# A change to a kernel

A Trainium2 kernel in raw Bass. Each change is traced through the code before it is run; then its result is given, and at the end why.

## The inputs

From the reference program:

~~~python
kernel_name = 'mk_conv_preact_d2_conv_nhwc192_93ac73'
~~~

The reference program's inputs, by name, type and shape:

~~~text
x: float32 [32, 56, 56, 192]
L0_conv_qkv_weight: float32 [576, 192]
L0_conv_qkv_bias: float32 [576]
L0_conv_proj_weight: float32 [192, 192]
L0_conv_proj_bias: float32 [192]
L0_conv_rel_bias_table: float32 [169, 6]
L1_conv_Wv: float32 [192, 192]
L1_conv_Wa: float32 [192, 486]
L1_conv_ba: float32 [486]
L1_conv_Wp: float32 [192, 192]
L1_conv_bp: float32 [192]
~~~

## The kernel

This version passes the check below. Parts that the changes do not touch are left out, as marked.

~~~python
from contextlib import ExitStack
import numpy as np
import concourse.bass as bass
from concourse import mybir
F32 = mybir.dt.float32
ALU = mybir.AluOpType
ACT = mybir.ActivationFunctionType
AX = mybir.AxisListType
B, H, W, C = 32, 56, 56, 192
HEADS, HD = 6, 32
WIN, SHIFT = 7, 3
NTOK = WIN * WIN
NWIN = H // WIN
ROW = NWIN * NTOK
CH = 96
NC = C // CH
HC = HEADS // NC
# ... lines 18 to 20 left out
PADW = 64
PAIRS = NWIN // 2
QSCALE = HD ** -0.5
LOGIT = HC * NTOK
K = 3
KK = K * K
HN = H // 2
HALF = HN // 2
SX = 32
IP = 32
RAS = 60
XT = 2 * HALF + 1
TC = K * XT
AH = HC * KK * KK
BN = 6
STAT_STEPS = 16 + 2 + 4 + 3
def at(eng, sem, value):
    if isinstance(value, int) and value <= 0:
        return
    eng.wait_ge(sem, value)
def past(eng, sem, value):
    at(eng, sem, value + 1)
def start_at_one(eng, *sems):
    for s in sems:
        eng.sem_inc(s, 1)
class Stats:
    def __init__(self, sb, sem, tag, psum, gmat, x_row, passed):
# ... lines 48 to 51 left out
        self.norm = sb("norm_" + tag, [CH, 2, 2, NC])
# ... lines 53 to 55 left out
        self.passed = passed
        self.step = sem("stat_step_" + tag)
        self.mm = sem("stat_mm_" + tag)
        self.psum, self.gmat, self.x_row = psum, gmat, x_row
    def rows(self, dve, i, rows):
        for row in rows:
            for c in range(NC):
                out = self.bn[:, c, bass.ds(row, 1), :].rearrange("p a n -> p (a n)")
                dve.bn_stats(out, self.x_row(i, row, c)).then_inc(self.step, 1)
    def aggregate(self, dve, i):
        dve.wait_ge(self.step, i * STAT_STEPS + 16)
        dve.sem_inc(self.passed, 1)
        for c in range(NC):
            dve.bn_aggr(self.mv[:, c, :], self.bn[:, c, :, :].rearrange("p a b -> p (a b)")) \
                .then_inc(self.step, 1)
    def mean_mm(self, pe, i):
        pe.wait_ge(self.step, i * STAT_STEPS + 18)
        pe.matmul(self.psum[:, 0:NC], self.gmat[:, :], self.mv[:, :, 0], start=True, stop=True) \
            .then_inc(self.mm, 1)
    def spread(self, dve, i):
        dve.wait_ge(self.mm, 2 * i + 1)
        dve.tensor_tensor(self.dev[:, :], self.mv[:, :, 0], self.psum[:, 0:NC], ALU.subtract) \
            .then_inc(self.step, 1)
        dve.tensor_copy(self.gmean[:, :], self.psum[:, 0:NC]).then_inc(self.step, 1)
        dve.wait_ge(self.step, i * STAT_STEPS + 20)
        dve.tensor_tensor(self.dev[:, :], self.dev[:, :], self.dev[:, :], ALU.mult) \
            .then_inc(self.step, 1)
        dve.wait_ge(self.step, i * STAT_STEPS + 21)
        dve.tensor_tensor(self.dev[:, :], self.dev[:, :], self.mv[:, :, 1], ALU.add) \
            .then_inc(self.step, 1)
    def var_mm(self, pe, i):
        pe.wait_ge(self.step, i * STAT_STEPS + 22)
        pe.matmul(self.psum[:, 0:NC], self.gmat[:, :], self.dev[:, :], start=True, stop=True) \
            .then_inc(self.mm, 1)
    def variance(self, dve, i):
        dve.wait_ge(self.mm, 2 * i + 2)
        dve.tensor_scalar(self.var[:, :], self.psum[:, 0:NC], GN_EPS, None, ALU.add).then_inc(self.step, 1)
    def root(self, act, i):
        act.wait_ge(self.step, i * STAT_STEPS + 23)
        act.activation(self.std[:, :], self.var[:, :], ACT.Sqrt).then_inc(self.rooted, 1)
    def affine(self, dve, i):
        scale = self.norm[:, bass.ds(i % 2, 1), 0, :].rearrange("p a c -> p (a c)")
        bias = self.norm[:, bass.ds(i % 2, 1), 1, :].rearrange("p a c -> p (a c)")
        dve.wait_ge(self.rooted, i + 1)
        dve.reciprocal(scale, self.std[:, :]).then_inc(self.step, 1)
        dve.wait_ge(self.step, i * STAT_STEPS + 24)
        dve.scalar_tensor_tensor(out=bias, in0=self.gmean[:, :], scalar=-1.0, in1=scale,
                                 op0=ALU.mult, op1=ALU.mult).then_inc(self.step, 1)
    def affine_of(self, i, c):
        return (self.norm[:, bass.ds(i % 2, 1), 0, c], self.norm[:, bass.ds(i % 2, 1), 1, c])
def window_layer(nc, x_in, x1, mv1, w_qkv, b_qk, b_v, w_proj, b_proj, rel, mask, gmat_d, kmask_d, ident_d):
    with ExitStack() as ctx:
        def sb(name, shape):
            return ctx.enter_context(nc.sbuf_tensor(name, shape, F32))
        def sem(name):
            return ctx.enter_context(nc.semaphore(name))
        bank = [ctx.enter_context(nc.psum_tensor(f"l0_bank{i}", [128, 512], F32)) for i in range(8)]
        QK, VB, PT, OB = bank[0:2], bank[2], bank[5:7], bank[7]
        SB = bank[3:5]
        x = sb("x", [CH, 2 * NWIN, NC, ROW])
# ... lines 116 to 122 left out
        kmask = sb("kmask", [CH, HC])
        ident = sb("ident", [128, 128])
        rel_sb = sb("rel_sb", [128, HEADS, NTOK])
        mask_sb = sb("mask_sb", [128, 2, PAIRS, NTOK])
        bias = sb("bias", [128, 2, PAIRS, HEADS, NTOK])
        xn = sb("xn", [CH, 2, NC, NWIN, PADW])
        q = sb("q", [CH, 2, NC, NWIN, PADW])
        kbd = sb("kbd", [CH, 2, NC, HC, ROW])
        vbd = sb("vbd", [128, 2, NWIN, 3, 2 * HD])
        logit = sb("logit", [128, PAIRS, HEADS, NTOK])
        prob = sb("prob", [128, 2, PAIRS, HEADS, PADW])
        top = sb("top", [128, PAIRS * HEADS])
        total = sb("total", [128, PAIRS * HEADS])
# ... lines 136 to 141 stand in the diff
        bias_ready = sem("bias_ready")
        x_loaded = sem("x_loaded")
        x_stored = sem("x_stored")
        xn_ready = sem("xn_ready")
        q_raw, q_ready = sem("q_raw"), sem("q_ready")
        k_raw, k_ready = sem("k_raw"), sem("k_ready")
        v_raw, v_ready = sem("v_raw"), sem("v_ready")
        s_raw, s_biased = sem("s_raw"), sem("s_biased")
        top_ready, centred = sem("top_ready"), sem("centred")
        exp_ready, total_ready, rtotal_ready = sem("exp_ready"), sem("total_ready"), sem("rtotal_ready")
# ... lines 152 to 156 left out
        measured, summed_up = sem("measured"), sem("summed_up")
        NCONST = 11
        stats = Stats(sb, sem, "l0", OB[0:CH, :], gmat,
                      lambda i, row, c: x[:, bass.ds((i * NWIN + row) % (2 * NWIN), 1), c, :]
                      .rearrange("p a n -> p (a n)"), sem("passed"))
        def x_row(r, c):
            return x[:, bass.ds(r % (2 * NWIN), 1), c, :].rearrange("p a (w n) -> p (a w) n", n=NTOK)
        def act_norm(act, r, i, s):
            at(act, stats.step, (i + 1) * STAT_STEPS)
            at(act, v_raw, 2 * (r - 1))
            for c in range(NC):
                scale, shift = stats.affine_of(i, c)
                act.activation(xn[:, s, c, :, 0:NTOK], x_row(r, c), ACT.Identity, bias=shift,
                               scale=scale).then_inc(xn_ready, 1)
        def pe_qk(pe, r, s, which):
            pe.wait_ge(xn_ready, 2 * (r + 1))
            for c in range(NC):
# ... lines 174 to 177 left out
                for kc in range(NC):
                    mm = pe.matmul(QK[c][0:CH, 0:ROW], wqkv[:, kc, which * C + c * CH:which * C + (c + 1) * CH],
                                   xn[:, s, kc, :, 0:NTOK], start=(kc == 0), stop=(kc == NC - 1))
                mm.then_inc(k_raw if which else q_raw, 1)
        def act_q(act, r, s):
            past(act, s_raw, 2 * (r - 1))
            for c in range(NC):
                act.wait_ge(q_raw, 2 * r + c + 1)
                act.activation(q[:, s, c, :, 0:NTOK],
                               QK[c][0:CH, 0:ROW].rearrange("p (w n) -> p w n", n=NTOK), ACT.Identity,
                               bias=bqs[:, c:c + 1], scale=QSCALE).then_inc(q_ready, 1)
        def dve_k(dve, r, s):
            past(dve, s_raw, 2 * (r - 1))
            for c in range(NC):
                dve.wait_ge(k_raw, 2 * r + c + 1)
                dve.scalar_tensor_tensor(
# ... lines 194 to 197 left out
                    op0=ALU.add, op1=ALU.mult).then_inc(k_ready, 1)
        def pe_v(pe, r, s, half):
            at(pe, v_ready, 2 * r + half)
            for p in range(2):
                for kc in range(NC):
                    mm = pe.matmul(VB[:, p * C:(p + 1) * C],
# ... lines 204 to 206 left out
            mm.then_inc(v_raw, 1)
        def dve_v(dve, r, s, half):
            past(dve, pv_done, 4 * (r - 1))
            dve.wait_ge(v_raw, 2 * r + half + 1)
            for w in range(2):
                for odd in range(2):
                    src = VB[64 * w:64 * w + 64, 0:2 * C].rearrange(
# ... lines 214 to 218 left out
        def pe_logits(pe, r, s, half):
            pe.wait_ge(k_ready, 2 * (r + 1))
            at(pe, s_biased, 2 * r + half)
            for p in range(2):
                for w in range(2):
                    win = 4 * half + 2 * p + w
                    for c in range(NC):
                        mm = pe.matmul(SB[p][64 * w:64 * w + 64, c * LOGIT:(c + 1) * LOGIT],
# ... lines 227 to 229 left out
            mm.then_inc(s_raw, 1)
        def dve_bias(dve, r, half, last_row):
            past(dve, s_raw, 2 * r + half + 1)
            at(dve, exp_ready, r)
            for p in range(2):
                add = dve.tensor_tensor(
# ... lines 236 to 238 left out
            add.then_inc(s_biased, 1)
        def dve_centre(dve, r):
            rows = logit[:, :, :, :].rearrange("p a h m -> p (a h) m")
            dve.wait_ge(s_biased, 2 * (r + 1))
            dve.tensor_reduce(top[:, :], rows, AX.X, ALU.max).then_inc(top_ready, 1)
            dve.wait_ge(top_ready, r + 1)
            dve.tensor_tensor(rows, rows, top[:, :].unsqueeze(2).broadcast_to([128, PAIRS * HEADS, NTOK]),
                              ALU.subtract).then_inc(centred, 1)
        def act_exp(act, r, s):
            act.wait_ge(centred, r + 1)
            past(act, pt_raw, 4 * (r - 1))
            act.activation(prob[:, s, :, :, 0:NTOK].rearrange("p a h m -> p (a h) m"),
                           logit[:, :, :, :].rearrange("p a h m -> p (a h) m"), ACT.Exp) \
                .then_inc(exp_ready, 1)
        def dve_total(dve, r, s):
            dve.wait_ge(exp_ready, r + 1)
            at(dve, prob_ready, r)
            dve.tensor_reduce(total[:, :], prob[:, s, :, :, 0:NTOK].rearrange("p a h m -> p (a h) m"),
                              AX.X, ALU.add).then_inc(total_ready, 1)
            dve.wait_ge(total_ready, r + 1)
            dve.reciprocal(rtotal[:, :], total[:, :]).then_inc(rtotal_ready, 1)
        def pool_scale(pool, r, s):
            pool.wait_ge(rtotal_ready, r + 1)
            pr = prob[:, s, :, :, 0:NTOK].rearrange("p a h m -> p (a h) m")
            pool.tensor_tensor(pr, pr, rtotal[:, :].unsqueeze(2).broadcast_to([128, PAIRS * HEADS, NTOK]),
                               ALU.mult).then_inc(prob_ready, 1)
        def pe_turn(pe, r, s, p):
# ... lines 266 to 268 left out
            for hp in range(3):
                mm = pe.transpose(PT[p % 2][:, hp * 128:(hp + 1) * 128],
                                  prob[:, s, p, 2 * hp:2 * hp + 2, :].rearrange("p h m -> p (h m)"),
                                  ident[:, :])
            mm.then_inc(pt_raw, 1)
        def pe_attend(pe, r, s, p):
# ... lines 275 to 279 left out
            for w in range(2):
                col = (2 * (p % 2) + w) * NTOK
                for hp in range(3):
                    rows = 64 * (hp % 2)
                    cols = col + (hp // 2) * (ROW // 2)
                    mm = pe.matmul(OB[rows:rows + 64, cols:cols + NTOK], vbd[:, s, 2 * p + w, hp, :],
                                   pt[:, p % 2, hp, 64 * w:64 * w + NTOK], start=True, stop=True)
            mm.then_inc(pv_done, 1)
        def act_turned(act, r, p):
            past(act, pt_raw, 4 * r + p + 1)
            past(act, pv_done, 4 * r + max(p - 1, 0))
            act.activation(pt[:, p % 2, :, :].rearrange("p h n -> p (h n)"), PT[p % 2][:, 0:384],
                           ACT.Copy).then_inc(pt_ready, 1)
        def act_outputs(act, r, s, half):
            past(act, pv_done, 4 * r + 2 * half + 2)
            lo, hi = half * (ROW // 2), (half + 1) * (ROW // 2)
            act.activation(o[:, s, 0, lo:hi], OB[:, 0:ROW // 2], ACT.Identity, bias=bv[:, 0:1])
            act.activation(o[0:64, s, 1, lo:hi], OB[0:64, ROW // 2:ROW], ACT.Identity,
                           bias=bv[0:64, 1:2]).then_inc(o_ready, 1)
        def pe_proj(pe, r, s, k_after):
            past(pe, o_ready, 2 * (r + 1))
            for c in range(NC):
                if k_after:
                    pe.wait_ge(k_ready, 2 * (r + 1) + c + 1)
                else:
                    past(pe, res_done, 2 * r)
                pe.matmul(QK[c][0:CH, 0:ROW], wp_sb[:, 0, c * CH:(c + 1) * CH], o[:, s, 0, :],
                          start=True, stop=False)
                pe.matmul(QK[c][0:CH, 0:ROW], wp_sb[0:64, 1, c * CH:(c + 1) * CH], o[0:64, s, 1, :],
                          start=False, stop=True).then_inc(proj_raw, 1)
        def dve_residual(dve, r):
            for c in range(NC):
                dve.wait_ge(proj_raw, 2 * r + c + 1)
                row = x[:, bass.ds(r % (2 * NWIN), 1), c, :].rearrange("p a n -> p (a n)")
                dve.scalar_tensor_tensor(out=row, in0=QK[c][0:CH, 0:ROW], scalar=bp[:, c:c + 1], in1=row,
# ... lines 315 to 321 stand in the diff
                    .then_inc(measured, 1)
        def dve_sum_up(dve, i):
# ... lines 324 to 331 stand in the diff
                pe_qk(pe, r + 1, 1 - s, 1)
            if statistics is not None:
                stats.mean_mm(pe, statistics)
            if front:
                pe_v(pe, r + 1, 1 - s, 0)
            if attend:
                pe_turn(pe, r, s, 0)
            if front:
                pe_logits(pe, r + 1, 1 - s, 0)
            if attend:
                pe_turn(pe, r, s, 1)
                if statistics is not None:
                    stats.var_mm(pe, statistics)
                    pe.wait_ge(stats.step, statistics * STAT_STEPS + 23)
# ... lines 346 to 394 left out
        def _(sp):
            for src, dst in ((w_qkv, wqkv[:, :, :]), (w_proj[0:128, :], wp_sb[:, 0, :]),
# ... lines 397 to 399 left out
                sp.dma_start(dst, src).then_inc(consts, 16)
            def load(i, slot):
                sp.dma_start(x[:, slot * NWIN:(slot + 1) * NWIN, :, :].rearrange("p a c n -> p (a c n)"),
                             x_in[bass.ds(i, 1), :, :].rearrange("a p n -> (a p) n")).then_inc(x_loaded, 16)
            def store(i, slot):
# ... lines 405 to 408 left out
                sp.wait_ge(x_stored, 16 * (i + 1))
            load(0, 0)
            sp.wait_ge(x_loaded, 16)
            load(1, 1)
            with sp.Fori(0, B // 2 - 1) as pair:
                for slot in range(2):
                    store(2 * pair + slot, slot)
                    sp.wait_ge(x_loaded, 16 * (2 * pair + slot + 2))
                    sp.wait_ge(measured, 2 * NWIN * (2 * pair + slot + 1))
# ... lines 418 to 438 left out
        def _(dve):
            dve.wait_ge(consts, 16 * NCONST)
            dve.tensor_scalar(bqs[:, :], bqk[:, 0:NC], QSCALE, None, ALU.mult).then_inc(bias_ready, 1)
            for last_row in range(2):
                for p in range(PAIRS):
                    dve.tensor_tensor(bias[:, last_row, p, :, :], rel_sb[:, :, :],
                                      mask_sb[:, last_row, p, :].unsqueeze(1)
                                      .broadcast_to([128, HEADS, NTOK]), ALU.add).then_inc(bias_ready, 1)
            dve.wait_ge(bias_ready, 9)
            dve.wait_ge(zeroed, 4)
            dve.wait_ge(x_loaded, 16)
# ... lines 450 to 455 left out
            def image(i, last):
                def pair(j0, step_rows=0, last_pair=False):
                    for k in range(2):
# ... lines 459 to 462 left out
                        if step_rows is not None and not last:
                            dve.wait_ge(x_loaded, 16 * (i + 2))
                            first = step_rows + 2 * k
# ... lines 466 to 477 left out
        def _(act):
            act.wait_ge(zeroed, 4)
            act.wait_ge(bias_ready, 9)
            act.wait_ge(x_loaded, 16)
# ... lines 482 to 484 left out
            def image(i, last):
# ... lines 486 to 493 left out
                if not last:
                    act.wait_ge(x_loaded, 16 * (i + 2))
# ... lines 496 to 500 left out
        def _(pe):
            pe.wait_ge(consts, 16 * NCONST)
            pe.wait_ge(zeroed, 4)
            stats.mean_mm(pe, 0)
            stats.var_mm(pe, 0)
            pe_step(pe, -1, 1, attend=False)
            def image(i, last):
                def pair(j0, last_pair=False):
                    for k in range(2):
                        pe_step(pe, i * NWIN + j0 + k, k, front=not (last and last_pair and k == 1),
                                statistics=i + 1 if last_pair and k == 0 and not last else None)
# ... lines 512 to 517 left out
def outlook_layer(nc, x1, mv, out, w_v, w_a, b_a, w_proj, b_proj, gmat_d):
    with ExitStack() as ctx:
        def sb(name, shape):
            return ctx.enter_context(nc.sbuf_tensor(name, shape, F32))
        def sem(name):
            return ctx.enter_context(nc.semaphore(name))
        bank = [ctx.enter_context(nc.psum_tensor(f"l1_bank{i}", [128, 512], F32)) for i in range(8)]
        OB, VB = bank[0:6], bank[6:8]
        IB = 5
        bank_rows = [range(i, min(i + IB, HN)) for i in range(0, HN, IB)]
# ... lines 528 to 534 stand in the diff
        rows = sb("rows", [CH, SLOTS, NC, ROW])
        wv = sb("wv", [CH, NC, C])
        wa = sb("wa", [CH, NC, 2 * AH])
        ba = sb("ba", [128, AH])
        wp_sb = sb("wp1", [CH, NC, C])
        bp = sb("bp1", [CH, NC])
        gmat = sb("gmat1", [CH, CH])
        norm = sb("norm1", [CH, 2, B, NC])
        xn = sb("xn1", [CH, 2, NC, 2, RAS, SX])
        y = sb("y", [CH, NC, RAS, RAS])
        rowsum = sb("rowsum", [CH, HALF, 2 * HALF])
        pooled = sb("pooled", [CH, NC, HALF, 2, IP])
        a = sb("a", [128, HALF, AH])
        top = sb("top1", [128, 1, HALF * KK])
        rtotal = sb("rtotal1", [128, HC, HALF * KK])
        z = sb("z", [CH, TC * SX])
        t = sb("t", [CH, TSLOTS, TC * IP])
        v = sb("v", [CH, HN, CH])
        o = sb("o1", [CH, HN, TC])
        consts, zeroed, passed = sem("consts1"), sem("zeroed1"), sem("passed1")
        normed = sem("normed")
# ... lines 556 to 562 stand in the diff
        total_ready, rtotal_ready = sem("total1_ready"), sem("rtotal1_ready")
        a_scaled, a_ready = sem("a_scaled"), sem("a_ready")
        z_begun, z_ready, t_ready = sem("z_begun"), sem("z_ready"), sem("t_ready")
        v_raw, v_ready = sem("v1_raw"), sem("v1_ready")
        o_raw, o_ready = sem("o1_raw"), sem("o1_ready")
# ... lines 568 to 573 stand in the diff
        STATS_PSUM = VB[0][0:CH, 0:B * NC]
        def flat(s):
            return s.rearrange("p i c -> p (i c)")
        def pe_norms(pe):
            pe.matmul(STATS_PSUM, gmat[:, :], flat(mv[:, :, :, 0]), start=True, stop=True).then_inc(normed, 1)
            pe.wait_ge(normed, 5)
            pe.matmul(STATS_PSUM, gmat[:, :], flat(mv[:, :, :, 0]), start=True, stop=True).then_inc(normed, 1)
            pe.wait_ge(normed, 7)
        def dve_norms(dve):
            dve.wait_ge(normed, 1)
            dve.tensor_tensor(flat(mv[:, :, :, 0]), flat(mv[:, :, :, 0]), STATS_PSUM, ALU.subtract) \
                .then_inc(normed, 1)
            dve.tensor_copy(flat(norm[:, 1, :, :]), STATS_PSUM).then_inc(normed, 1)
            dve.wait_ge(normed, 3)
            dve.tensor_tensor(flat(mv[:, :, :, 0]), flat(mv[:, :, :, 0]), flat(mv[:, :, :, 0]), ALU.mult) \
                .then_inc(normed, 1)
            dve.wait_ge(normed, 4)
            dve.tensor_tensor(flat(mv[:, :, :, 0]), flat(mv[:, :, :, 0]), flat(mv[:, :, :, 1]), ALU.add) \
                .then_inc(normed, 1)
            dve.wait_ge(normed, 6)
            dve.tensor_scalar(flat(mv[:, :, :, 0]), STATS_PSUM, GN_EPS, None, ALU.add).then_inc(normed, 1)
            scale, bias = flat(norm[:, 0, :, :]), flat(norm[:, 1, :, :])
            dve.wait_ge(normed, 8)
            dve.reciprocal(scale, flat(mv[:, :, :, 0])).then_inc(normed, 1)
# ... lines 598 to 622 stand in the diff
                                 xn[:, s, c, 1, SHIFT + 1:RAS, SX - SHIFT:SX]).then_inc(xn_ready, 1)
                pool.tensor_copy(xn[:, s, c, 1, SHIFT + 1:RAS, 0:SHIFT + 1],
                                 xn[:, s, c, 0, SHIFT + 1:RAS, 2 * HALF:SX]).then_inc(xn_ready, 1)
            pool.wait_ge(xn_ready, 6 * i + 4)
            pool.sem_inc(passed, 1)
            for c in range(NC):
                pool.tensor_copy(xn[:, s, c, :, 1:SHIFT + 1, :], xn[:, s, c, :, H + 1:RAS, :]) \
                    .then_inc(xn_ready, 1)
        def dve_pool(dve, i, s):
            dve.wait_ge(xn_ready, 6 * (i + 1))
            for n in range(POOLS):
                c, f, i0 = n // 4, n // 2 % 2, HALF * (n % 2)
                at(dve, pooled_ready, POOLS * i + n)
                r0, r1 = 1 + 2 * i0, 1 + 2 * (i0 + HALF)
                dve.tensor_tensor(rowsum[:, :, :], xn[:, s, c, f, r0:r1:2, 1:2 * HALF + 1],
                                  xn[:, s, c, f, r0 + 1:r1 + 1:2, 1:2 * HALF + 1], ALU.add) \
                    .then_inc(rowsum_ready, 1)
                dve.wait_ge(rowsum_ready, POOLS * i + n + 1)
                pair = rowsum[:, :, :].rearrange("p i (j b) -> p i j b", b=2)
                dve.tensor_tensor(pooled[:, c, :, f, i0:i0 + HALF].rearrange("p j i -> p i j"),
# ... lines 643 to 678 stand in the diff
            act.wait_ge(a_centred, HC * i + h + 1)
            act.activation(part(h), part(h), ACT.Exp, scale=QSCALE).then_inc(a_exp, 1)
        def dve_total(dve, i, h):
            dve.wait_ge(a_exp, HC * i + h + 1)
            at(dve, a_scaled, HC * i)
            dve.tensor_reduce(rtotal[:, h, :].rearrange("P (j p) -> P j p", p=KK), part(h), AX.X, ALU.add) \
                .then_inc(total_ready, 1)
# ... lines 686 to 702 stand in the diff
            pool.tensor_tensor(left, left, right, ALU.add).then_inc(a_ready, 1)
        def act_spread(act, i, hs):
            g, h = hs // HC, hs % HC
            act.wait_ge(a_ready, HC * i + h + 1)
            at(act, t_ready, NH * i + hs)
            for p0, p1 in ((0, 2 * K), (2 * K, KK)):
                if p0:
                    act.wait_ge(z_begun, K * (NH * i + hs + 1))
                for qy in range(K):
# ... lines 712 to 718 stand in the diff
            dve.wait_ge(z_ready, K * (NH * i + hs + 1))
            past(dve, o_raw, NB * (NG * i + (hs - TSLOTS) // HC + 1))
# ... lines 721 to 729 stand in the diff
                        mm = pe.matmul(VB[kb % 2][0:CH, k * CH:(k + 1) * CH],
                                       xn[:, s, kc, f, 2 * row:2 * row + K, :].rearrange("p r x -> p (r x)"),
                                       wv[:, kc, c * CH:(c + 1) * CH], start=(kc == 0), stop=(kc == NC - 1))
                mm.then_inc(v_raw, 1)
        def act_values(act, i, g, kb):
            past(act, v_raw, NB * (NG * i + g) + kb + 1)
            r = bank_rows[kb]
            act.activation(v[:, r.start:r.stop, :].rearrange("p i d -> p (i d)"),
                           VB[kb % 2][0:CH, 0:len(r) * CH], ACT.Copy).then_inc(v_ready, 1)
        def pe_heads(pe, i, g):
            pe.wait_ge(t_ready, NH * i + HC * (g + 1))
            if g == 0:
                past(pe, res_done, 2 * NWIN * i)
            for kb in range(NB):
                pe.wait_ge(v_ready, NB * (NG * i + g) + kb + 1)
                if g > 0:
                    pe.wait_ge(o_ready, NB * (NG * i + g - 1) + kb + 1)
                for k, row in enumerate(bank_rows[kb]):
                    for h in range(HC):
                        turned = t[:, (HC * g + h) % TSLOTS, :].rearrange("p (n i) -> p n i", i=IP)
                        mm = pe.matmul(OB[kb][32 * h:32 * h + 32, k * TC:(k + 1) * TC],
                                       v[:, row, HD * h:HD * (h + 1)], turned[:, :, row],
                                       start=True, stop=True)
                mm.then_inc(o_raw, 1)
        def act_outputs(act, i, g, kb):
            past(act, o_raw, NB * (NG * i + g) + kb + 1)
            past(act, folded, FOLDS * i + FOLDED[g])
            r = bank_rows[kb]
            act.activation(o[:, r.start:r.stop, :].rearrange("p i n -> p (i n)"),
                           OB[kb][0:CH, 0:len(r) * TC], ACT.Copy).then_inc(o_ready, 1)
        def pool_fold(pool, i, g):
            c, f = g // 2, g % 2
            pool.wait_ge(o_ready, NB * (NG * i + g + 1))
            if g == 0:
                past(pool, proj_raw, 2 * NWIN * i)
            pool.sem_inc(passed, 1)
# ... lines 766 to 770 left out
            for n, (py, x0, x1_, add) in enumerate(steps):
# ... lines 772 to 774 left out
                src = out[:, i0:HN, x0:x1_, py]
                if add:
                    past(pool, folded, FOLDS * i + FOLDED[g] + n)
                    pool.tensor_tensor(dst, dst, src, ALU.add).then_inc(folded, 1)
                else:
                    pool.tensor_copy(dst, src).then_inc(folded, 1)
        def pool_wrap_y(pool, i):
            past(pool, folded, FOLDS * (i + 1))
            pool.sem_inc(passed, 1)
            for c in range(NC):
                pool.tensor_copy(y[:, c, 1:H + 1, W + 1:RAS], y[:, c, 1:H + 1, 1:SHIFT + 1]).then_inc(y_ready, 1)
            pool.wait_ge(y_ready, 4 * i + 2)
            pool.sem_inc(passed, 1)
            for c in range(NC):
                pool.tensor_copy(y[:, c, H + 1:RAS, 1:RAS], y[:, c, 1:SHIFT + 1, 1:RAS]).then_inc(y_ready, 1)
        def proj_bank(row, c):
            return OB[2 * (row % 3) + c][0:CH, 0:ROW]
        def pe_proj(pe, i):
            pe.wait_ge(y_ready, 4 * (i + 1))
            for row in range(NWIN):
                if row >= 3:
                    past(pe, res_done, 2 * (NWIN * i + row - 2))
                first = WIN * row + SHIFT + 1
                for c in range(NC):
                    for kc in range(NC):
                        mm = pe.matmul(proj_bank(row, c), wp_sb[:, kc, c * CH:(c + 1) * CH],
# ... lines 801 to 803 left out
                    mm.then_inc(proj_raw, 1)
        def dve_residual(dve, i, row):
            dve.wait_ge(res_loaded[row % SLOTS], 16 * (ops * i + row // SLOTS + 1))
            for c in range(NC):
                past(dve, proj_raw, 2 * (NWIN * i + row) + c + 1)
                r = rows[:, row % SLOTS, c, :]
                dve.scalar_tensor_tensor(out=r, in0=proj_bank(row, c), scalar=bp[:, c:c + 1], in1=r,
                                         op0=ALU.add, op1=ALU.add).then_inc(res_done, 1)
        block = ctx.enter_context(nc.Block())
        def images(engine, image):
            with engine.Fori(0, B // 2 - 1) as pair:
# ... lines 815 to 819 left out
        def _(sp):
            for src, dst in ((w_v, wv[:, :, :]), (w_a, wa[:, :, :]), (w_proj, wp_sb[:, :, :]),
                             (b_proj, bp[:, :]), (gmat_d, gmat[:, :]),
                             (b_a[0:1, :].broadcast_to([64, AH]), ba[0:64, :]),
                             (b_a[1:2, :].broadcast_to([64, AH]), ba[64:128, :])):
                sp.dma_start(dst, src).then_inc(consts, 16)
            def dram_row(dram, i, row):
                return dram[bass.ds(i, 1), :, NC * ROW * row:NC * ROW * (row + 1)].rearrange("a p n -> (a p) n")
            def ring(row):
                return rows[:, row % SLOTS, :, :].rearrange("p c n -> p (c n)")
            def load_for_norm(i):
                for row in range(NWIN):
# ... lines 832 to 838 stand in the diff
            def wait_stored(i, row):
                past(sp, out_stored[row % SLOTS], 16 * (ops * i + row // SLOTS + 1))
            def image(i, s, last):
                if not last:
                    load_for_norm(i + 1)
                for row in range(SLOTS):
# ... lines 845 to 851 stand in the diff
                    sp.dma_start(dram_row(out, i, row), ring(row)).then_inc(out_stored[row % SLOTS], 16)
                    if 1 <= row <= SLOTS:
                        wait_stored(i, row - 1)
                        load_for_residual(i, row - 1 + SLOTS)
                if last:
# ... lines 857 to 863 stand in the diff
            start_at_one(pool, o_raw, v_raw, folded, proj_raw, res_done, *out_stored)
            for t0 in (xn[:, :, :, :, :, :], pooled[:, :, :, :, :], z[:, :], y[:, :, :, :]):
                pool.memset(t0, 0.0).then_inc(zeroed, 1)
            pool_wrap_xn(pool, 0, 0)
            for h in range(HC):
# ... lines 869 to 875 stand in the diff
                if not last:
                    for h in range(HC):
                        pool_scale(pool, i + 1, h)
            images(pool, image)
        @block.vector
        def _(dve):
# ... lines 882 to 887 stand in the diff
                dve_turn(dve, 0, hs)
# ... lines 889 to 907 stand in the diff
                    for kb in range(NB * h // HC, NB * (h + 1) // HC):
                        act_values(act, i, 0, kb)
                    act_exp(act, i, h)
                for h in range(HC):
# ... lines 912 to 940 stand in the diff
            images(act, image)
        @block.tensor
        def _(pe):
            pe.wait_ge(consts, 16 * 7)
            pe.wait_ge(zeroed, 4)
            pe_norms(pe)
            pe_logits(pe, 0)
            pe_values(pe, 0, 0, 0)
            def image(i, s, last):
                for g in range(NG):
                    pe_heads(pe, i, g)
                    if g < NG - 1:
                        pe_values(pe, i, g + 1, s)
                if not last:
# ... lines 955 to 958 left out
def preact_block(nc, x, w_qkv, b_qk, b_v, w_proj, b_proj, rel, mask, gmat, kmask, ident, w_v, w_a, b_a,
                 w_proj1, b_proj1, out):
    x1 = nc.dram_tensor("x1_scratch", [B, CH, NWIN * NC * ROW], F32, kind="Internal").ap()
    with nc.sbuf_tensor("mv1", [CH, B, NC, 2], F32) as mv1:
        window_layer(nc, x, x1, mv1, w_qkv, b_qk, b_v, w_proj, b_proj, rel, mask, gmat, kmask, ident)
        outlook_layer(nc, x1, mv1, out, w_v, w_a, b_a, w_proj1, b_proj1, gmat)
# ... lines 965 to 990 left out
    return np.ascontiguousarray(np.roll(x.reshape(B, H, W, C), (SHIFT, SHIFT), axis=(1, 2)))
# ... lines 992 to 1027 left out
~~~

## The check

Each version is built for the chip and then run in the instruction-level simulator with its race detector on. The run must end, and the outputs must be finite and agree with the reference within bounds. A version can fail by a data race, a semaphore race, a deadlock, NaN or inf, wrong values, a read of memory that it has not written, or a refusal by the build. The simulator fills memory that was never written with NaN and refuses most reads of bytes that still belong to an earlier tile.

## Change 1, to the kernel above

~~~diff
--- before.py
+++ after.py
@@ -136,6 +136,7 @@
         rtotal = sb("rtotal", [128, PAIRS * HEADS])
         pt = sb("pt", [128, 2, 3, 128])
         o = sb("o", [128, 2, 2, ROW])
+        aggregate = sb("aggregate", [CH, NC, 2])
         bn1 = sb("bn1", [CH, NC, NWIN, BN])
         consts = sem("consts")
         zeroed = sem("zeroed")
@@ -315,7 +316,8 @@
                                          op0=ALU.add, op1=ALU.add).then_inc(res_done, 1)
         def dve_measure(dve, r, i, row):
             past(dve, res_done, 2 * (r + 1))
-            past(dve, summed_up, 2 * i)
+            past(dve, summed_up, 3 * i)
+            dve.sem_inc(stats.passed, 1)
             for c in range(NC):
                 dve.bn_stats(bn1[:, c, bass.ds(row, 1), :].rearrange("p a n -> p (a n)"),
                              x[:, bass.ds(r % (2 * NWIN), 1), c, :].rearrange("p a n -> p (a n)")) \
@@ -324,8 +326,10 @@
             dve.wait_ge(measured, 2 * NWIN * (i + 1))
             dve.sem_inc(stats.passed, 1)
             for c in range(NC):
-                dve.bn_aggr(mv1[:, bass.ds(i, 1), c, :].rearrange("p a n -> p (a n)"),
-                            bn1[:, c, :, :].rearrange("p a b -> p (a b)")).then_inc(summed_up, 1)
+                dve.bn_aggr(aggregate[:, c, :], bn1[:, c, :, :].rearrange("p a b -> p (a b)"))                     .then_inc(summed_up, 1)
+            past(dve, summed_up, 3 * i + 2)
+            dve.tensor_copy(mv1[:, bass.ds(i, 1), :, :].rearrange("p a c n -> p (a c n)"),
+                            aggregate[:, :, :].rearrange("p c n -> p (c n)")).then_inc(summed_up, 1)
         def pe_step(pe, r, s, attend=True, front=True, statistics=None):
             if front:
                 pe_qk(pe, r + 1, 1 - s, 0)
@@ -528,7 +532,11 @@
         NB = len(bank_rows)
         NG = NC * 2
         NH = NG * HC
-        JP = HALF // 2
+        PP = KK * KK
+        LB = 5
+        bank_pos = [range(j, min(j + LB, HALF)) for j in range(0, HALF, LB)]
+        NL = len(bank_pos)
+        LBS = HC * NL
         SLOTS = 4
         TSLOTS = 4
         ops = NWIN // SLOTS
@@ -556,7 +564,7 @@
         x_loaded = [sem(f"x_loaded{s}") for s in range(SLOTS)]
         res_loaded = [sem(f"res_loaded{s}") for s in range(SLOTS)]
         out_stored = [sem(f"out_stored{s}") for s in range(SLOTS)]
-        xn_raw, xn_ready = sem("xn1_raw"), sem("xn1_ready")
+        xn_act, xn_dve, xn_ready = sem("xn1_act"), sem("xn1_dve"), sem("xn1_ready")
         rowsum_ready, pooled_ready = sem("rowsum_ready"), sem("pooled_ready")
         a_raw, a_biased = sem("a_raw"), sem("a_biased")
         top_ready, a_centred, a_exp = sem("top1_ready"), sem("a_centred"), sem("a_exp")
@@ -568,6 +576,7 @@
         folded, y_ready = sem("folded"), sem("y_ready")
         proj_raw, res_done = sem("proj1_raw"), sem("res1_done")
         NORMS = 2 * NC
+        ACT_ROWS, DVE_ROWS = [2, 5, 7], [0, 1, 3, 4, 6]
         POOLS = NC * 2 * 2
         FOLDED = [0, 3, 8, 11]
         FOLDS = 16
@@ -598,25 +607,37 @@
             dve.wait_ge(normed, 9)
             dve.scalar_tensor_tensor(out=bias, in0=bias, scalar=-1.0, in1=scale,
                                      op0=ALU.mult, op1=ALU.mult).then_inc(normed, 1)
+            dve.wait_ge(normed, 10)
         def act_norms(act):
             act.wait_ge(normed, 7)
             act.activation(flat(mv[:, :, :, 0]), flat(mv[:, :, :, 0]), ACT.Sqrt).then_inc(normed, 1)
             act.wait_ge(normed, 10)
+        def norm_pieces(i, s, row):
+            first = WIN * row + SHIFT + 1
+            return [(xn[:, s, c, f, first:first + WIN, SHIFT + 1:SX].rearrange("p r (w n) -> p w r n", n=WIN),
+                     rows[:, row % SLOTS, c, f * ROW // 2:(f + 1) * ROW // 2]
+                     .rearrange("p (w r n) -> p w r n", r=WIN, n=WIN),
+                     norm[:, 0, bass.ds(i, 1), c], norm[:, 1, bass.ds(i, 1), c])
+                    for c in range(NC) for f in range(2)]
         def act_norm(act, i, s, row):
             act.wait_ge(x_loaded[row % SLOTS], 16 * (ops * i + row // SLOTS + 1))
-            if row == 0:
+            if row == ACT_ROWS[0]:
                 past(act, v_raw, NG * NB * (i - 1))
-            for c in range(NC):
-                scale, shift = norm[:, 0, bass.ds(i, 1), c], norm[:, 1, bass.ds(i, 1), c]
-                first = WIN * row + SHIFT + 1
-                for f in range(2):
-                    act.activation(xn[:, s, c, f, first:first + WIN, SHIFT + 1:SX]
-                                   .rearrange("p r (w n) -> p w r n", n=WIN),
-                                   rows[:, row % SLOTS, c, f * ROW // 2:(f + 1) * ROW // 2]
-                                   .rearrange("p (w r n) -> p w r n", r=WIN, n=WIN),
-                                   ACT.Identity, bias=shift, scale=scale).then_inc(xn_raw, 1)
+            for raster, x, scale, shift in norm_pieces(i, s, row):
+                act.activation(raster, x, ACT.Identity, bias=shift, scale=scale).then_inc(xn_act, 1)
+        def dve_norm(dve, i, s, row):
+            dve.wait_ge(x_loaded[row % SLOTS], 16 * (ops * i + row // SLOTS + 1))
+            if row == DVE_ROWS[0]:
+                past(dve, v_raw, NG * NB * (i - 1))
+            for raster, x, scale, shift in norm_pieces(i, s, row):
+                dve.tensor_scalar(raster, x, scale, shift, ALU.mult, ALU.add).then_inc(xn_dve, 1)
+        def wait_normed(engine, i, row):
+            for sem_, own in ((xn_act, ACT_ROWS), (xn_dve, DVE_ROWS)):
+                upto = len([r for r in own if r <= row])
+                if row in own or row == NWIN - 1:
+                    engine.wait_ge(sem_, NORMS * (len(own) * i + upto))
         def pool_wrap_xn(pool, i, s):
-            pool.wait_ge(xn_raw, NORMS * NWIN * (i + 1))
+            wait_normed(pool, i, NWIN - 1)
             pool.sem_inc(passed, 1)
             for c in range(NC):
                 pool.tensor_copy(xn[:, s, c, 0, SHIFT + 1:RAS, 1:SHIFT + 1],
@@ -643,36 +664,40 @@
                                   pair[:, :, :, 0], pair[:, :, :, 1], ALU.add).then_inc(pooled_ready, 1)
         def pe_logits(pe, i):
             pe.wait_ge(pooled_ready, POOLS * (i + 1))
-            for jp in range(JP):
-                if jp < 2:
+            for n in range(LBS):
+                h, js = n // NL, bank_pos[n % NL]
+                if n < 2:
                     at(pe, v_ready, NG * NB * i)
                 else:
-                    pe.wait_ge(a_biased, JP * i + jp - 1)
-                for j in range(2):
+                    pe.wait_ge(a_biased, LBS * i + n - 1)
+                for k, j in enumerate(js):
                     for kc in range(NC):
                         for hc in range(NC):
-                            mm = pe.matmul(VB[jp % 2][64 * hc:64 * hc + 64, j * AH:(j + 1) * AH],
-                                           pooled[:, kc, 2 * jp + j, :, :].rearrange("p f i -> p (f i)"),
-                                           wa[:, kc, hc * AH:(hc + 1) * AH], start=(kc == 0), stop=(kc == NC - 1))
+                            first = hc * AH + h * PP
+                            mm = pe.matmul(VB[(n + 1) % 2][64 * hc:64 * hc + 64, k * PP:(k + 1) * PP],
+                                           pooled[:, kc, j, :, :].rearrange("p f i -> p (f i)"),
+                                           wa[:, kc, first:first + PP], start=(kc == 0), stop=(kc == NC - 1))
                 mm.then_inc(a_raw, 1)
         def part(h):
-            return a[:, :, h * KK * KK:(h + 1) * KK * KK].rearrange("P j (p q) -> P j p q", q=KK)
-        def dve_logits(dve, i):
-            at(dve, z_ready, K * NH * i)
-            for jp in range(JP):
-                dve.wait_ge(a_raw, JP * i + jp + 1)
-                dve.scalar_tensor_tensor(out=a[:, 2 * jp:2 * jp + 2, :],
-                                         in0=VB[jp % 2][:, 0:2 * AH].rearrange("p (j a) -> p j a", j=2),
-                                         scalar=0.25, in1=ba[:, :].unsqueeze(1).broadcast_to([128, 2, AH]),
-                                         op0=ALU.mult, op1=ALU.add).then_inc(a_biased, 1)
+            return a[:, :, h * PP:(h + 1) * PP].rearrange("P j (p q) -> P j p q", q=KK)
+        def dve_logits(dve, i, n):
+            h, js = n // NL, bank_pos[n % NL]
+            if n == 0:
+                at(dve, z_ready, K * NH * i)
+            dve.wait_ge(a_raw, LBS * i + n + 1)
+            dve.scalar_tensor_tensor(out=a[:, js.start:js.stop, h * PP:(h + 1) * PP],
+                                     in0=VB[(n + 1) % 2][:, 0:len(js) * PP].rearrange("p (j a) -> p j a", a=PP),
+                                     scalar=0.25, in1=ba[:, h * PP:(h + 1) * PP].unsqueeze(1)
+                                     .broadcast_to([128, len(js), PP]),
+                                     op0=ALU.mult, op1=ALU.add).then_inc(a_biased, 1)
         def wide(s, h):
             return s[:, h, :].rearrange("P (j p) -> P j p", p=KK).unsqueeze(3).broadcast_to([128, HALF, KK, KK])
-        def dve_centre(dve, i, h):
-            if h == 0:
-                dve.wait_ge(a_biased, JP * (i + 1))
+        def dve_top(dve, i, h):
+            dve.wait_ge(a_biased, LBS * i + NL * (h + 1))
             at(dve, a_centred, HC * i + h)
             dve.tensor_reduce(top[:, 0, :].rearrange("P (j p) -> P j p", p=KK), part(h), AX.X, ALU.max) \
                 .then_inc(top_ready, 1)
+        def dve_centre(dve, i, h):
             dve.wait_ge(top_ready, HC * i + h + 1)
             dve.tensor_tensor(part(h), part(h), wide(top, 0), ALU.subtract).then_inc(a_centred, 1)
         def act_exp(act, i, h):
@@ -686,17 +711,20 @@
             dve.wait_ge(total_ready, HC * i + h + 1)
             dve.reciprocal(rtotal[:, h, :], rtotal[:, h, :]).then_inc(rtotal_ready, 1)
         def dve_softmax(dve, i):
-            dve_logits(dve, i)
-            dve_centre(dve, i, 0)
-            dve_centre(dve, i, 1)
-            dve_total(dve, i, 0)
+            between = {3: (dve_top, 0), 4: (dve_centre, 0), 5: (dve_top, 1), 6: (dve_centre, 1),
+                       7: (dve_total, 0), 8: (dve_total, 1)}
+            for n in range(LBS):
+                dve_logits(dve, i, n)
+                if n in between:
+                    step, h = between[n]
+                    step(dve, i, h)
+            dve_top(dve, i, 2)
             dve_centre(dve, i, 2)
-            dve_total(dve, i, 1)
             dve_total(dve, i, 2)
         def pool_scale(pool, i, h):
             pool.wait_ge(rtotal_ready, HC * i + h + 1)
             pool.tensor_tensor(part(h), part(h), wide(rtotal, h), ALU.mult).then_inc(a_scaled, 1)
-            first = h * KK * KK
+            first = h * PP
             left = a[:, 0:HALF - 1, first + 2 * K * KK + K - 1:first + KK * KK:K]
             right = a[:, 1:HALF, first:first + K * KK:K]
             pool.wait_ge(a_scaled, HC * i + h + 1)
@@ -712,7 +740,7 @@
                     first = z[32 * qy:32 * qy + 32, p0 * SX:p0 * SX + 1]
                     diagonal = bass.AP(first.tensor, first.offset,
                                        [[first.ap[0][0], 32], [SX, p1 - p0], [2 * K * SX + 2, HALF], [1, K]])
-                    src = a[32 * g:32 * g + 32, :, h * KK * KK:(h + 1) * KK * KK].rearrange(
+                    src = a[32 * g:32 * g + 32, :, h * PP:(h + 1) * PP].rearrange(
                         "P j (p u v) -> P u p j v", u=K, v=K)[:, qy, p0:p1, :, :]
                     act.activation(diagonal, src, ACT.Copy).then_inc(z_ready if p0 else z_begun, 1)
         def dve_turn(dve, i, hs):
@@ -721,9 +749,9 @@
             dve.transpose(t[:, hs % TSLOTS, :], z[:, :]).then_inc(t_ready, 1)
         def pe_values(pe, i, g, s):
             c, f = g // 2, g % 2
-            if g == 0:
-                pe.wait_ge(a_biased, JP * (i + 1))
             for kb in range(NB):
+                if g == 0 and kb < 2:
+                    pe.wait_ge(a_biased, LBS * (i + 1) - 1 + kb)
                 at(pe, v_ready, NB * (NG * i + g) + kb - 1)
                 for k, row in enumerate(bank_rows[kb]):
                     for kc in range(NC):
@@ -832,7 +860,7 @@
                     if row < SLOTS:
                         past(sp, out_stored[row], 16 * ops * (i - 1))
                     else:
-                        sp.wait_ge(xn_raw, NORMS * (NWIN * i + row - SLOTS + 1))
+                        wait_normed(sp, i, row - SLOTS)
                     sp.dma_start(ring(row), dram_row(x1, i, row)).then_inc(x_loaded[row % SLOTS], 16)
             def load_for_residual(i, row):
                 sp.dma_start(ring(row), dram_row(x1, i, row)).then_inc(res_loaded[row % SLOTS], 16)
@@ -845,7 +873,7 @@
                     if last:
                         past(sp, out_stored[row], 16 * ops * i)
                     else:
-                        sp.wait_ge(xn_raw, NORMS * (NWIN * (i + 1) + SLOTS + row + 1))
+                        wait_normed(sp, i + 1, SLOTS + row)
                     load_for_residual(i, row)
                 for row in range(NWIN):
                     past(sp, res_done, 2 * (NWIN * i + row + 1))
@@ -857,7 +885,7 @@
                     for row in range(SLOTS, NWIN):
                         wait_stored(i, row)
             load_for_norm(0)
-            sp.wait_ge(xn_raw, NORMS * NWIN)
+            wait_normed(sp, 0, NWIN - 1)
             images(sp, image)
         @block.gpsimd
         def _(pool):
@@ -869,7 +897,7 @@
                 pool_scale(pool, 0, h)
             def image(i, s, last):
                 for g in range(NG):
-                    if g == NG - 1 and not last:
+                    if g == NG - 2 and not last:
                         pool_wrap_xn(pool, i + 1, 1 - s)
                     pool_fold(pool, i, g)
                 pool_wrap_y(pool, i)
@@ -882,6 +910,8 @@
             dve.wait_ge(consts, 16 * 7)
             dve.wait_ge(zeroed, 4)
             dve_norms(dve)
+            for row in DVE_ROWS:
+                dve_norm(dve, 0, 0, row)
             dve_pool(dve, 0, 0)
             dve_softmax(dve, 0)
             for hs in range(HC):
@@ -889,19 +919,22 @@
             def image(i, s, last):
                 for hs in range(HC, NH):
                     dve_turn(dve, i, hs)
+                    if hs % HC == 0 and not last:
+                        for row in DVE_ROWS[2 * (hs // HC - 1):2 * (hs // HC)]:
+                            dve_norm(dve, i + 1, 1 - s, row)
                 if not last:
                     dve_pool(dve, i + 1, 1 - s)
                     dve_softmax(dve, i + 1)
                 for row in range(NWIN):
                     dve_residual(dve, i, row)
-                    if not last and row % 2 == 1 and row // 2 < HC:
-                        dve_turn(dve, i + 1, row // 2)
+                    if not last and row in (1, 3, 4):
+                        dve_turn(dve, i + 1, {1: 0, 3: 1, 4: 2}[row])
             images(dve, image)
         @block.scalar
         def _(act):
             act.wait_ge(zeroed, 4)
             act_norms(act)
-            for row in range(NWIN):
+            for row in ACT_ROWS:
                 act_norm(act, 0, 0, row)
             def begin(i):
                 for h in range(HC):
@@ -912,29 +945,20 @@
                     act_spread(act, i, h)
             begin(0)
             def image(i, s, last):
-                norm_rows = [row for row in range(NWIN)] if not last else []
-                def norm_some(n):
-                    for row in norm_rows[:n]:
-                        act_norm(act, i + 1, 1 - s, row)
-                    del norm_rows[:n]
                 for g in range(NG):
                     more = g < NG - 1
-                    if g == NG - 2:
-                        norm_some(NWIN)
                     if more:
                         act_spread(act, i, HC * (g + 1))
                     for kb in range(NB):
                         act_outputs(act, i, g, kb)
-                        if kb == 1:
-                            norm_some(1)
+                        if kb == 1 and more and not last:
+                            act_norm(act, i + 1, 1 - s, ACT_ROWS[g])
                         if kb == 3 and more:
                             act_spread(act, i, HC * (g + 1) + 1)
                     if more:
                         for kb in range(NB):
                             act_values(act, i, g + 1, kb)
-                            if kb in (0, 4):
-                                norm_some(1)
-                            if kb == 2:
+                            if kb == 1:
                                 act_spread(act, i, HC * (g + 1) + 2)
                 if not last:
                     begin(i + 1)
~~~

### Trace

1. Hunks in order.
   - Layer 0 gains `aggregate` [96, 2, 2].
   - `dve_measure` waits on `3 * i` and adds a `sem_inc`; `dve_sum_up` aggregates into `aggregate`, then copies to `mv1`, for three `summed_up` increments per image.
   - Layer 1 constants: `PP`, `LB`, `bank_pos`, `NL`, `LBS` replace `JP`.
   - `xn_raw` splits into `xn_act` and `xn_dve`; rows split into `ACT_ROWS` and `DVE_ROWS`.
   - `dve_norms` gains a wait on `normed` 10; `norm_pieces`, `dve_norm` and `wait_normed` are new.
   - `pe_logits`/`dve_logits` go head by head through `VB[(n + 1) % 2]`; `dve_centre` splits into `dve_top` and `dve_centre`.
   - `dve_softmax` interleaves softmax steps with the bias steps.
   - `pe_values` waits per bank on `a_biased`.
   - SP waits use `wait_normed`; Pool wraps xn one group earlier.
   - DVE norms rows inside `image`; ACT's row and spread positions move.

2. Does the three-count of `summed_up` hold? `past` adds one, matching a start at one; the initial increment is in left-out lines, but the old `past(dve, summed_up, 2 * i)` has the same form. For i=0 the two `bn_aggr` bring it to 3, `past(..., 2)` waits 3, and the copy makes 4. Image 1's measure waits `3 + 1 = 4`, so `bn1` and `aggregate` are reused only after the copy. For i=31 the wait before the copy is 96 = 1 + 93 + 2. `aggregate` is written before it is read. This closes.

3. Is the bank parity sound? HALF=14 gives j ranges 0-4, 5-9, 10-13, so NL=3 and LBS=9. A bank holds 5·81=405 of 512 fp32 columns. n=0 uses VB[1], n=1 VB[0], n=7 VB[0], n=8 VB[1]. For n=2, `a_biased >= 1` means n=0 in VB[1] was drained; for n=8, `>= 7` means n=6 was drained. In `pe_values`, kb=0 writes VB[0] after 8 biases (n=7 drained) and kb=1 writes VB[1] after 9 (n=8 drained). `STATS_PSUM` in VB[0] is last read at `normed` 7, which `pe_norms` awaits. No same-bank overlap.

4. Does accumulation survive the order kc outside, hc inside? The outputs are partitions 0-63 and 64-127, different quadrants. The Trainium skill's PSUM page clears written-bits per bank and written quadrant, so hc=1's start does not disturb hc=0. Each j finishes both kc before the next j starts. Weight column `hc * AH + h * PP` matches `ba` and `a`. Values are right.

5. Norm rows: can the ring overwrite an unread row? Row 4 loads into slot 0 after `wait_normed(.., 0)`: `xn_dve >= 4 * (5i + 1)`. Row 5 needs two DVE rows, row 6 needs ACT's row 2 (`xn_act >= 4 * (3i + 1)`), row 7 needs three DVE rows. Residual loads for slots 0 to 3 await rows 4, 5, 6, 7 in turn, with both semaphores at row 7. The slot protections are complete. `DVE_ROWS[0:2]`, `[2:4]`, `[4:6]` give [0,1], [3,4], [6].

6. xn reuse: for image 2, `past(v_raw, 24)` waits 25, so all of image 0's values have read slot 0. ACT and DVE each hold this wait at their first row. Its pooling was complete before those values, since PE first waited on `pooled_ready`. The tensor_scalar operands are SBUF with two [96,1] fp32 scalars, which the vector page allows.

7. Does the earlier Pool wrap stall? At g=2 it awaits ACT row 7, which follows `act_outputs(g=2, kb=1)`, needing `FOLDED[2]` = 8 folds from g=0 and g=1. Those precede the wrap. DVE row 6 follows turn 9, whose spread opens ACT's g=2. No cycle here.

8. Now the new softmax order, for image 0. DVE runs n=0..3, top 0, n=4, centre 0, n=5, top 1, n=6, centre 1, n=7, then `between[7]` is `dve_total(0)`. It does `dve.wait_ge(a_exp, HC * i + h + 1)`, i.e. `a_exp >= 1`. At this point `a_biased` is 8, and n=8 is issued only afterwards. What does ACT require before its first exp?

9. ACT's `begin(0)`, h=0, prints `for kb in range(NB * h // HC, NB * (h + 1) // HC)`, then `act_values`, then `act_exp(act, i, h)`. HN=28 and IB=5 give NB=6, so kb covers 0 and 1. `act_values(0,0,0)` awaits `v_raw >= 2`; `act_values(0,0,1)` awaits `v_raw >= 3`. `v_raw` starts at 1 through Pool's `start_at_one`.

10. PE finishes `pe_logits(0)`: n=8 needs `a_biased >= 7`, available. Then `pe_values` kb=0 waits `9 - 1 + 0 = 8`, also available, and `v_raw` becomes 2. kb=1 waits `9 - 1 + 1 = 9`. Only `dve_logits` increments `a_biased`, and its ninth increment is n=8.

11. Is there any escape? ACT's queue is in order, so exp(0) cannot pass values(1). DVE cannot pass the `a_exp` wait. PE cannot pass `a_biased >= 9`. The printed `start_at_one` list contains neither `a_exp` nor `a_biased`. The cycle is DVE `a_exp >= 1` → ACT `v_raw >= 3` → PE `a_biased >= 9` → DVE n=8. In the old order all logits preceded `dve_total(0)`, so `a_biased` was complete first. Every timing arrives here in image 0.

12. Forecast: the layer-0 edits, parity, norm split and wrap move all close, while the three-engine cycle in layer 1's first softmax is certain on every schedule. The run should stop there, before any output row is stored, with no earlier race found.

Verdict before the run: it deadlocks (chance of passing: 3 in 100).

### Result

The version deadlocked.

~~~text
DeadlockException: Deadlock detected!
simulate(): machine quiescent with 63 timeline(s) still parked — deadlock:
  core 0 I-10277: parked on SemWait { wait: SyncWait { sync_type: semaphore, id: 150, ant_name: Some("xn1_dve"), wait_mode: sem_ge_reg, wait_value: None, wait_reg: Some("SP_tmp_2969") }, receive_overhead_ns: 0 }
  core 0 I-3443: parked on SemWait { wait: SyncWait { sync_type: semaphore, id: 160, ant_name: Some("rtotal1_ready"), wait_mode: sem_ge_imm, wait_value: Some(1), wait_reg: None }, receive_overhead_ns: 35 }
  core 0 I-3921: parked on SemWait { wait: SyncWait { sync_type: semaphore, id: 158, ant_name: Some("a_exp"), wait_mode: sem_ge_imm, wait_value: Some(1), wait_reg: None }, receive_overhead_ns: 7 }
[cut]
~~~

## Trying a fix

Steps 8 to 11 found this: the wait for `a_exp` at 1 is DVE's in `dve_total(dve, 0, 0)`, and Pool's wait for `rtotal1_ready` at 1 follows from it. The first total must come after `dve_logits` n=8, so that `a_biased` reaches 9.

~~~diff
--- before.py
+++ after.py
@@ -713,5 +713,5 @@
         def dve_softmax(dve, i):
             between = {3: (dve_top, 0), 4: (dve_centre, 0), 5: (dve_top, 1), 6: (dve_centre, 1),
-                       7: (dve_total, 0), 8: (dve_total, 1)}
+                       8: (dve_total, 0)}
             for n in range(LBS):
                 dve_logits(dve, i, n)
@@ -721,4 +721,5 @@
             dve_top(dve, i, 2)
             dve_centre(dve, i, 2)
+            dve_total(dve, i, 1)
             dve_total(dve, i, 2)
         def pool_scale(pool, i, h):
~~~

All nine bias steps now precede the first `a_exp` wait, so PE can fill bank 1, ACT can pass its second `act_values`, and exp 0 runs. Heads 1 and 2 are centred by waits on DVE alone or on steps already released. Each head keeps one total, so no count changes. The remaining risk is a fault in the steady images that image 0 hid, in row norms, ring loads or left-out PE order; the printed waits there close. Chance of passing: 88 in 100.

The patched version passed the check.

The run confirms that the cycle is gone and that no second fault stood behind it in the simulator; the patched version was not run on a chip. The patch cures the fault, but the cause's "must come after" is too strong: moving `act_exp(act, i, 0)` ahead of the values copies in `begin` would also open the cycle. The patch gives up total 0 between n=7 and n=8. It also moves total 1 behind `dve_centre(dve, i, 2)`, which the cycle did not require.

## Why change 1 failed

The rule comes from the code's waits and queue order: a wait in an in-order queue must not stand ahead of an increment on which its own release depends, through whatever queues. Before the change, `dve_softmax` issued the whole of `dve_logits` before any total, and this protected `begin`. A chip would hang too (not run): the Trainium skill's page on debugging hangs names unsatisfiable semaphore waits as a cause.

The trace in hindsight. The forecast was right. Steps 8 to 11 decided it, and they hold. Step 2 rested partly on the left-out start value of `summed_up`. The failing run stopped too early to settle the rest of step 12's closures, such as the row split for later images. The patched version keeps the layer-0 edits, the bank parity, the row split and the earlier Pool wrap unchanged and passes, so the check found no fault in them together. No run tested any of them alone.

To carry over. When steps of one engine's loop are interleaved with waits on another engine, list what that other in-order queue must finish first. Follow each such wait back to the last increment it needs, and see whether that increment is issued behind the new wait.
